# A change to a kernel

A Trainium2 kernel in raw Bass. Each change is traced through the code before it is run; then its result is given, and at the end why.

## The inputs

From the reference program:

~~~python
kernel_name = 'mk_flamingo_gated_d1_seqx_r8_f94d82'
~~~

The reference program's inputs, by name, type and shape:

~~~text
x: float32 [64, 128, 128]
ctx_1024: float32 [64, 77, 128]
g_xattn: float32 [1]
g_ffn: float32 [1]
L0_xattn_Wk: float32 [128, 128]
L0_xattn_Wq: float32 [128, 128]
L0_xattn_Wv: float32 [128, 128]
L0_ffn_sim_matrix: float32 [128, 16]
L0_ffn_gates: float32 [16]
L0_ffn_q_proj: float32 [16, 128, 128]
L0_ffn_k_proj: float32 [16, 128, 128]
L0_ffn_v_proj: float32 [16, 128, 128]
L0_ffn_o_proj: float32 [16, 128, 128]
~~~

## The kernel

This version passes the check below. Parts that the changes do not touch are left out, as marked.

~~~python
from contextlib import ExitStack
import concourse.bass as bass
from concourse import mybir
ALU = mybir.AluOpType
ACT = mybir.ActivationFunctionType
F32 = mybir.dt.float32
F16 = mybir.dt.float16
U32 = mybir.dt.uint32
I32 = mybir.dt.int32
AX_X = mybir.AxisListType.X
ABSMAX = bass.bass_isa.ReduceOp.absmax
P = 128
G = 4
Q, K, V, O = range(4)
EPS = 1e-5
X_UP = 4096.0
W_UP = 16384.0
Z_SLOTS = 4
SUM_SLOTS = 8
SUM_STEPS = 6
GATE_STEPS = 13
EXP_AT = 8
Z_LATE = {0: (10, 11), 1: (12, 13), 2: (14, 15)}
Z_EARLY = {8: (0,), 9: (1,), 10: (2, 3), 11: (4,), 12: (5, 6), 13: (7,), 14: (8,), 15: (9,)}
EARLY = 10
def flamingo_gated_moe_attention(nc, x, ctx_in, g_xattn, g_ffn, Wk, Wq, Wv, sim_matrix, gates,
                                 q_proj, k_proj, v_proj, o_proj, out):
    B, T, C = x.shape
    _, S, _ = ctx_in.shape
    E = sim_matrix.shape[1]
    assert T == P and C == P and E == 16 and B % G == 0
    NG = B // G
    N = G * P
    LOOP = (3, NG - 3)
    CHUNK = B // 4
    RSQRT_C = float(P) ** -0.5
    with ExitStack() as ctx:
        def sb(name, shape, dt=F32):
            return ctx.enter_context(nc.sbuf_tensor(name, shape, dt))
        def psum(name):
            return ctx.enter_context(nc.psum_tensor(name, [P, N], F32))
        def sem(name):
            return ctx.enter_context(nc.semaphore(name))
        x_all = sb("x_all", [P, B, C])
        ctx_g = sb("ctx_g", [S, G, C])
        w_hi = sb("w_hi", [P, 4, E, P], F16)
        w_lo = sb("w_lo", [P, 4, E, P], F16)
# ... lines 48 to 123 left out
        o_hi = sb("o_hi", [P, N], F16)
        o_lo = sb("o_lo", [P, N], F16)
        w_out = sb("w_out", [P, G, E])
        parts = sb("parts", [P, SUM_SLOTS, 4, P])
        acc_p = [psum("acc_q"), psum("acc_k"), psum("acc_v")]
        wb_p = psum("wb")
        y_p = [psum("y0"), psum("y1")]
# ... lines 131 to 136 left out
        out_stored = sem("out_stored")
# ... lines 138 to 198 left out
        oT_ps = sem("oT_ps")
        o_hi_done = sem("o_hi_done")
        o_lo_done = sem("o_lo_done")
        rsum_c_done = sem("rsum_c_done")
        rs_c_done = sem("rs_c_done")
        w_out_done = sem("w_out_done")
        y_ps = sem("y_ps")
        y_scaled = sem("y_scaled")
        sum_step = sem("sum_step")
        block = ctx.enter_context(nc.Block())
        def wait(eng, s, count):
            if not isinstance(count, int) or count > 0:
                eng.wait_ge(s, count)
        def plain(eng):
            eng.sem_inc(passed, 1)
        def cap(groups):
            return min(groups, NG) if isinstance(groups, int) else groups
        def has(g):
            return not isinstance(g, int) or 0 <= g < NG
        def passes(eng, body, loads=()):
            for i in range(-2, LOOP[0]):
                body(i)
            for load in loads:
                eng.wait_ge(load, 16)
            with eng.Fori(LOOP[0], LOOP[1]) as i:
                body(i)
            for i in range(LOOP[1], NG + 2):
                body(i)
        def z_work(i, s):
            late = [(i, e) for e in Z_LATE.get(s, ())] if has(i) else []
            return late + ([(i + 1, e) for e in Z_EARLY.get(s, ())] if has(i + 1) else [])
        def wait_low(eng, g, e):
            if e < EARLY:
                wait(eng, lo_pool, EARLY * g + e + 1)
            else:
                wait(eng, lo_dve, (E - EARLY) * g + e - EARLY + 1)
        def rows(t, g, b):
            return t[:, bass.ds(G * g + b, 1), :].rearrange("p a c -> p (a c)")
        def tok(b):
            return slice(b * P, (b + 1) * P)
        @block.sync
        def _(sp):
            x_v = x.rearrange("b n c -> n b c")
            c_v = ctx_in.rearrange("b s c -> s b c")
            sp.dma_start(x_all[:, 0:CHUNK, :], x_v[:, 0:CHUNK, :]).then_inc(x_in[0], 16)
            for dst, src in ((wq_sb, Wq), (wk_sb, Wk), (wv_sb, Wv), (sim_sb, sim_matrix)):
                sp.dma_start(dst[:], src).then_inc(small_in, 16)
            sp.dma_start(gx[:], g_xattn.partition_broadcast(P)).then_inc(small_in, 16)
            sp.dma_start(gf[:], g_ffn.partition_broadcast(P)).then_inc(small_in, 16)
            sp.dma_start(gates_b[:], gates.partition_broadcast(P)).then_inc(small_in, 16)
            sp.dma_start(ctx_g[:], c_v[:, 0:G, :]).then_inc(ctx_loaded, 16)
            for m, w in enumerate((q_proj, k_proj, v_proj, o_proj)):
                sp.dma_start(stage[:, m], w.rearrange("e c h -> c e h")).then_inc(proj_in[m], 16)
            for c in range(1, 4):
                sp.dma_start(x_all[:, c * CHUNK:(c + 1) * CHUNK, :],
                             x_v[:, c * CHUNK:(c + 1) * CHUNK, :]).then_inc(x_in[c], 16)
            o_v = out.rearrange("b n c -> n b c")
            def load_context(g):
                sp.wait_ge(ctxT_ps, g)
                sp.dma_start(ctx_g[:], c_v[:, bass.ds(G * g, G), :]).then_inc(ctx_loaded, 16)
            def store(g):
                sp.wait_ge(sum_step, G * SUM_STEPS * g + G * SUM_STEPS)
                sp.dma_start(o_v[:, bass.ds(G * g, G), :], x_all[:, bass.ds(G * g, G), :]).then_inc(out_stored, 16)
            for g in range(1, 5):
                load_context(g)
            with sp.Fori(5, NG) as g:
                load_context(g)
                store(g - 5)
            for g in range(NG - 5, NG):
                store(g)
            sp.wait_ge(out_stored, 16 * NG)
        @block.gpsimd
        def _(pool):
            nc.gpsimd.memset(ident[:], 0.0).then_inc(pool_set, 1)
            nc.gpsimd.memset(ident16[:], 0.0).then_inc(pool_set, 1)
            nc.gpsimd.memset(sel[:], 0.0).then_inc(pool_set, 1)
            nc.gpsimd.memset(ones[:], 1.0)
            nc.gpsimd.memset(minus_half[:], -0.5)
            nc.gpsimd.memset(plus_half[:], 0.5)
            nc.gpsimd.iota(iota_i[:], pattern=[[1, E]], base=0, channel_multiplier=0).then_inc(pool_set, 1)
            pool.wait_ge(pool_set, 4)
            for m in (ident, ident16):
                nc.gpsimd.affine_select(out=m[:], in_=m[:], compare_op=ALU.not_equal, fill=1.0, base=0,
                                        pattern=[[-1, P]], channel_multiplier=1)
            nc.gpsimd.affine_select(out=sel[:], in_=sel[:], compare_op=ALU.not_equal, fill=1.0, base=0,
                                    pattern=[[-1, E], [0, P]], channel_multiplier=1).then_inc(pool_set, 1)
            pool.wait_ge(pool_set, 5)
            nc.gpsimd.affine_select(out=sel[:], in_=sel[:], compare_op=ALU.not_equal, fill=1.0, base=-E,
                                    pattern=[[-1, E], [0, P]], channel_multiplier=1).then_inc(consts, 1)
            def setup_norms():
                pool.wait_ge(prep_dve, 3)
                nc.gpsimd.tensor_tensor(sim_nrm[:], sim_sq[:], plus_half[:], ALU.pow).then_inc(nrm_root, 1)
            def setup_max():
                pool.wait_ge(wmax_done, 4)
                nc.gpsimd.partition_all_reduce(wmax_all[:], wmax[:], P, ABSMAX).then_inc(wmax_shared, 1)
            def first_rstd(g):
                wait(pool, bn1_done, 2 * g + 2)
                plain(pool)
                nc.gpsimd.tensor_scalar(rstd1[:], mv1[:, :, 1], EPS, None, ALU.add).then_inc(rstd1_done, 1)
                wait(pool, rstd1_done, 2 * g + 1)
                nc.gpsimd.tensor_tensor(rstd1[:], rstd1[:], minus_half[:], ALU.pow).then_inc(rstd1_done, 1)
            def second_rstd(g):
                wait(pool, bn2_done, 2 * g + 2)
                plain(pool)
                nc.gpsimd.tensor_scalar(rstd2[:], mv2[:, :, 1], EPS, None, ALU.add)
                wait(pool, rnorm_done, g)
                plain(pool)
                nc.gpsimd.tensor_scalar(norm2[:], mv2[:, :, 1], float(C), None, ALU.mult).then_inc(rstd2_done, 1)
                wait(pool, rstd2_done, 2 * g + 1)
                nc.gpsimd.tensor_tensor(rstd2[:], rstd2[:], minus_half[:], ALU.pow).then_inc(rstd2_done, 1)
                nc.gpsimd.tensor_tensor(norm2[:], norm2[:], plus_half[:, 0:G], ALU.pow).then_inc(norm_step, 1)
                wait(pool, norm_step, 2 * g + 1)
                nc.gpsimd.tensor_tensor(norm2[:], norm2[:], rstd2[:], ALU.mult).then_inc(norm_step, 1)
            def body(i):
                g1, g2, gc, gd = i + 2, i + 1, i - 1, i - 2
                if isinstance(i, int) and i == -2:
                    first_rstd(0)
                def z_low(g, e):
                    wait(pool, z_hi_done, E * g + e + 1)
                    nc.gpsimd.tensor_tensor(z[:, 1, e, :], z_full[:, e % Z_SLOTS, :], z[:, 0, e, :],
                                            ALU.subtract).then_inc(lo_pool, 1)
                def sum_pairs(g, k):
                    b, q = divmod(k, E // 4)
                    slot = k % SUM_SLOTS
                    if k in (4, 8, 12):
                        sum_rest(g, b - 1)
                    if q % 2 == 1:
                        wait(pool, y_scaled, 4 * G * g + k + 1)
                        nc.gpsimd.tensor_tensor(parts[:, slot - 1], parts[:, slot - 1], parts[:, slot],
                                                ALU.add).then_inc(sum_step, 1)
                    if k == 4 * G - 1:
                        sum_rest(g, G - 1)
                def sum_rest(g, b):
                    first = 4 * b % SUM_SLOTS
                    n = SUM_STEPS * (G * g + b)
                    wait(pool, sum_step, n + 2)
                    nc.gpsimd.tensor_tensor(parts[:, first], parts[:, first], parts[:, first + 2],
                                            ALU.add).then_inc(sum_step, 1)
                    wait(pool, sum_step, n + 3)
                    nc.gpsimd.tensor_tensor(parts[:, first, 0:2], parts[:, first, 0:2], parts[:, first, 2:4],
                                            ALU.add).then_inc(sum_step, 1)
                    wait(pool, sum_step, n + 4)
                    nc.gpsimd.tensor_tensor(parts[:, first, 0], parts[:, first, 0], parts[:, first, 1],
                                            ALU.add).then_inc(sum_step, 1)
                    wait(pool, sum_step, n + 5)
                    plain(pool)
                    nc.gpsimd.tensor_tensor(rows(x_all, g, b), rows(x_all, g, b), parts[:, first, 0],
                                            ALU.add).then_inc(sum_step, 1)
                for s in range(E):
                    for g, e in z_work(i, s):
                        if e < EARLY:
                            z_low(g, e)
                    if s < 8 and has(gd):
                        sum_pairs(gd, 8 + s)
                    if s >= 9 and has(gc):
                        sum_pairs(gc, s - 9)
                    if s == 8 and has(gc):
                        wait(pool, rsum_c_done, gc + 1)
                        if isinstance(i, int):
                            pool.wait_ge(prep_dve, 6)
                        plain(pool)
                        nc.gpsimd.tensor_scalar(rs_c[:], rsum_c[:], out_scale[:], None,
                                                ALU.mult).then_inc(rs_c_done, 1)
                        wait(pool, rs_c_done, gc + 1)
                        wait(pool, y_scaled, 4 * G * gc)
                        plain(pool)
                        nc.gpsimd.tensor_tensor(w_out[:], w_all[:, bass.ds(G * gc, G), :],
                                                rs_c[:].unsqueeze(2).broadcast_to([P, G, E]),
                                                ALU.mult).then_inc(w_out_done, 1)
                    if s == 11 and has(g1 + 1):
                        first_rstd(g1 + 1)
                    if s == 4 and isinstance(i, int) and i == -2:
                        setup_norms()
                    if s == 13 and isinstance(i, int) and i == -2:
                        setup_max()
                if has(g1):
                    second_rstd(g1)
                if has(gc):
                    sum_pairs(gc, 7)
            passes(pool, body)
        @block.scalar
        def _(act):
            act.wait_ge(small_in, 16 * 7)
            nc.scalar.activation(tanh_x[:], gx[:], ACT.Tanh)
            nc.scalar.activation(tanh_f[:], gf[:], ACT.Tanh)
            nc.scalar.activation(sig[:], gates_b[:], ACT.Sigmoid).then_inc(tanh_done, 1)
            act.wait_ge(tanh_done, 1)
            act.wait_ge(prep_pe, 2)
            nc.scalar.activation(m_qk[:], acc_p[Q][:, 0:P], ACT.Copy)
            nc.scalar.activation(wvT[:], acc_p[K][:, 0:P], ACT.Copy, scale=tanh_x[:]).then_inc(tanh_done, 1)
            def weight_high(m):
                act.wait_ge(prep_dve, 5)
                nc.scalar.activation(w_hi[:, m], stage[:, m], ACT.Copy, scale=w_up[:, m:m + 1]).then_inc(hi_done, 1)
            def z_high(g, e):
                wait(act, z_full_done, E * g + e + 1)
                wait(act, expert_used, E * (g - 1) + e + 1)
                nc.scalar.activation(z[:, 0, e, :], z_full[:, e % Z_SLOTS, :], ACT.Copy).then_inc(z_hi_done, 1)
            def body(i):
                g1, g2, gc = i + 2, i + 1, i - 1
                for s in range(E):
                    if s == E - 1 and has(i):
                        wait(act, cscore_ps, i)
                        wait(act, v_ps, i)
                        for m, dst in enumerate((qT, kT, vT)):
                            wait(act, acc_ps[m], i + 1)
                            nc.scalar.activation(dst[:], acc_p[m][:], ACT.Copy,
                                                 scale=1.0 / (X_UP * W_UP)).then_inc(acc_sb[m], 1)
                    if s == 2 and has(gc):
                        wait(act, cmax_done, 2 * gc + 2)
                        wait(act, cpT_ps, gc)
# ... lines 409 to 416 left out
                    if s == 0 and has(gc):
                        wait(act, v_ps, gc + 1)
                        wait(act, oT_ps, gc)
                        nc.scalar.activation(v_sb[:].rearrange("p b h -> p (b h)"), m0[:],
                                             ACT.Copy).then_inc(v_tok_sb, 1)
                    if s == 2 and has(g2):
                        wait(act, x2T_ps, g2 + 1)
                        wait(act, z_full_done, E * g2)
                        nc.scalar.activation(x2T[:], m0[:], ACT.Copy, scale=X_UP).then_inc(x2T_sb, 1)
                    if s in (3, 6, 8, 10) and isinstance(i, int) and i == -1:
                        weight_high((3, 6, 8, 10).index(s))
                    if s == 3 and has(g1):
                        wait(act, xnT_ps, g1 + 1)
                        wait(act, qxT_ps, g1)
                        nc.scalar.activation(xnT[:], m1[:], ACT.Copy).then_inc(xnT_sb, 1)
                    if s == 5 and has(g2):
                        wait(act, gate_arg_done, g2 + 1)
                        nc.scalar.activation(gate_e[:], gate_arg[:], ACT.Exp).then_inc(gate_exp, 1)
                    if s == 5 and has(gc):
                        wait(act, cpT_ps, gc + 1)
                        wait(act, oT_ps, gc)
                        nc.scalar.activation(pcT[:], m1[:], ACT.Copy).then_inc(cpT_sb, 1)
                    if s == 6 and has(g1):
                        wait(act, qxT_ps, g1 + 1)
                        wait(act, xscore_ps, g1)
                        nc.scalar.activation(qxT[:], m0[:], ACT.Copy, scale=RSQRT_C).then_inc(qxT_sb, 1)
                        wait(act, ctxT_ps, g1 + 1)
                        wait(act, vx_ps, g1)
                        nc.scalar.activation(ctxT[:], m1[:, 0:G * S], ACT.Copy).then_inc(ctxT_sb, 1)
                    if s == 7 and has(g2):
                        wait(act, wT_ps, g2 + 1)
                        wait(act, wb_ps, E * g2)
                        nc.scalar.activation(w_splitT[:], m1[0:2 * E, 0:N // 2].bitcast(F16),
                                             ACT.Copy).then_inc(wT_sb, 1)
                    if s == 8 and has(gc):
                        wait(act, oT_ps, gc + 1)
                        wait(act, y_ps, 4 * G * gc)
                        nc.scalar.activation(o_hi[:], m0[:], ACT.Copy).then_inc(o_hi_done, 1)
                    if s == 9 and has(g1):
                        wait(act, xmax_done, g1 + 1)
# ... lines 457 to 461 left out
                                                        accum_out=sum_x[:, b:b + 1])
                        last.then_inc(xexp_done, 1)
                    if s == 10 and has(g1):
                        wait(act, vx_ps, g1 + 1)
                        wait(act, att_ps, g1)
                        nc.scalar.activation(vx[:], m0[0:S, :], ACT.Copy).then_inc(vx_sb, 1)
                    if s == 12 and has(g1):
                        wait(act, pxT_ps, g1 + 1)
                        nc.scalar.activation(pxT[:], m1[0:S, :], ACT.Copy).then_inc(pxT_sb, 1)
            passes(act, body)
        @block.vector
        def _(dve):
            def stats(g, src, bn, mv, done):
                plain(dve)
                for b in range(G):
                    last = nc.vector.bn_stats(bn[:, b, :], rows(src, g, b))
                last.then_inc(done, 1)
                wait(dve, done, 2 * g + 1)
                plain(dve)
                for b in range(G):
                    last = nc.vector.bn_aggr(mv[:, b, :], bn[:, b, :])
                last.then_inc(done, 1)
            def setup():
                dve.wait_ge(small_in, 16 * 7)
                nc.vector.tensor_tensor(sim_sq[:], sim_sb[:], sim_sb[:], ALU.mult).then_inc(prep_dve, 1)
                dve.wait_ge(consts, 1)
                nc.vector.tensor_copy(iota_f[:], iota_i[:]).then_inc(prep_dve, 1)
                dve.wait_ge(prep_pe, 3)
                nc.vector.tensor_copy(sim_sq[:], acc_p[V][:, 0:E]).then_inc(prep_dve, 1)
            def weight_max(m):
                dve.wait_ge(proj_in[m], 16)
                nc.vector.tensor_reduce(wmax[:, m:m + 1], stage[:, m].rearrange("p e h -> p (e h)"), AX_X,
                                        ALU.max, apply_absolute_value=True).then_inc(wmax_done, 1)
            def setup_weights():
                dve.wait_ge(nrm_root, 1)
                step = prep_chain
                nc.vector.tensor_scalar(sim_nrm[:], sim_nrm[:], 1e-12, None, ALU.max).then_inc(step, 1)
                dve.wait_ge(step, 1)
                nc.vector.reciprocal(sim_nrm[:], sim_nrm[:]).then_inc(step, 1)
                dve.wait_ge(step, 2)
                nc.vector.tensor_tensor(sn[:], sim_sb[:], sim_nrm[:], ALU.mult).then_inc(prep_dve, 1)
                dve.wait_ge(wmax_shared, 1)
                nc.vector.tensor_scalar(wmax_all[:], wmax_all[:], 2.0 ** -60, 2.0 ** 60, ALU.max,
                                        ALU.min).then_inc(step, 1)
                dve.wait_ge(step, 3)
                nc.vector.tensor_scalar(w_pow[:].bitcast(U32), wmax_all[:].bitcast(U32), 0x7F800000, None,
                                        ALU.bitwise_and).then_inc(step, 1)
                dve.wait_ge(step, 4)
                nc.vector.reciprocal(w_up[:], w_pow[:]).then_inc(step, 1)
                nc.vector.tensor_scalar(score_scale[:], w_pow[:, Q:Q + 1], w_pow[:, K:K + 1], RSQRT_C,
                                        ALU.mult, ALU.mult)
                nc.vector.tensor_scalar(out_scale[:], w_pow[:, V:V + 1], w_pow[:, O:O + 1], 1.0 / W_UP,
                                        ALU.mult, ALU.mult).then_inc(step, 1)
                dve.wait_ge(step, 6)
                nc.vector.tensor_scalar(w_up[:], w_up[:], W_UP, None, ALU.mult).then_inc(prep_dve, 1)
                dve.wait_ge(tanh_done, 1)
                nc.vector.tensor_scalar(out_scale[:], out_scale[:], tanh_f[:], None, ALU.mult).then_inc(prep_dve, 1)
            def weight_low(m):
                dve.wait_ge(hi_done, m + 1)
                nc.vector.scalar_tensor_tensor(
                    out=w_lo[:, m].rearrange("p e h -> p (e h)"), in0=stage[:, m].rearrange("p e h -> p (e h)"),
                    scalar=w_up[:, m:m + 1], in1=w_hi[:, m].rearrange("p e h -> p (e h)"),
                    op0=ALU.mult, op1=ALU.subtract).then_inc(lo_done, 1)
            def gate_logits(g):
                def link(ins, n):
                    ins.then_inc(gate_step, 1)
                    dve.wait_ge(gate_step, GATE_STEPS * g + n)
# ... lines 529 to 539 left out
                def link(ins, n):
                    ins.then_inc(gate_step, 1)
                    dve.wait_ge(gate_step, GATE_STEPS * g + n)
# ... lines 543 to 561 left out
                def link(ins, n):
                    ins.then_inc(gate_step, 1)
                    dve.wait_ge(gate_step, GATE_STEPS * g + n)
# ... lines 565 to 576 left out
            def z_scale(g, e):
                n = E * g + e
                wait(dve, wb_ps, n + 1)
                if e >= Z_SLOTS:
                    wait_low(dve, g, e - Z_SLOTS)
                else:
                    wait_low(dve, g - 1, E + e - Z_SLOTS)
                nc.vector.tensor_tensor(z_full[:, e % Z_SLOTS, :], wb_p[:], x2T[:],
                                        ALU.mult).then_inc(z_full_done, 1)
            def z_low(g, e):
                wait(dve, z_hi_done, E * g + e + 1)
                nc.vector.tensor_tensor(z[:, 1, e, :], z_full[:, e % Z_SLOTS, :], z[:, 0, e, :],
                                        ALU.subtract).then_inc(lo_dve, 1)
            def scale_outputs(g, k):
                b, q = divmod(k, E // 4)
                slot = k % SUM_SLOTS
                wait(dve, y_ps, 4 * G * g + k + 1)
                if k == 0:
                    wait(dve, w_out_done, g + 1)
                if q == 0:
                    wait(dve, sum_step, SUM_STEPS * (G * g + b - 1))
                nc.vector.tensor_tensor(parts[:, slot], y_p[k % 2][:].rearrange("p (e c) -> p e c", e=4),
                                        w_out[:, b, 4 * q:4 * q + 4].unsqueeze(2).broadcast_to([P, 4, P]),
                                        ALU.mult).then_inc(y_scaled, 1)
            def normed(g, dst, mv, rstd, done):
                for b in range(G):
                    last = nc.vector.tensor_scalar(dst[:, b, :], rows(x_all, g, b), mv[:, b, 0:1],
                                                   rstd[:, b:b + 1], ALU.subtract, ALU.mult)
                last.then_inc(done, 1)
            def first_stats(g):
                if isinstance(g, int):
                    dve.wait_ge(x_in[g * G // CHUNK], 16)
                wait(dve, rstd1_done, 2 * g)
                stats(g, x_all, bn1, mv1, bn1_done)
            def body(i):
                g1, g2, gc, gd = i + 2, i + 1, i - 1, i - 2
                first, second = isinstance(i, int) and i == -2, isinstance(i, int) and i == -1
                if first:
                    first_stats(0)
                    setup()
                for s in range(E):
                    zs = z_work(i, s)
                    for g, e in zs[:-1]:
                        z_scale(g, e)
                    if s < 8 and has(gd):
                        scale_outputs(gd, 8 + s)
                    if s >= 9 and has(gc):
                        scale_outputs(gc, s - 9)
                    if s == 2 and has(g1):
                        wait(dve, rstd1_done, 2 * g1 + 2)
                        wait(dve, xnT_ps, g1)
                        normed(g1, xn, mv1, rstd1, xn_done)
                    for g, e in zs[-1:]:
                        z_scale(g, e)
                    if s == 0 and has(g2):
                        wait(dve, rstd2_done, 2 * g2 + 2)
                        wait(dve, x2T_ps, g2)
                        normed(g2, x2, mv2, rstd2, x2_done)
                    if s == 1 and has(gc):
# ... lines 636 to 640 left out
                        nc.vector.tensor_scalar(nmax_c[:], nmax_c[:], score_scale[:], None,
                                                ALU.mult).then_inc(cmax_done, 1)
                    if s == 3 and has(g2):
                        wait(dve, norm_step, 2 * g2 + 2)
                        nc.vector.tensor_scalar(rnorm2[:], norm2[:], 1e-12, X_UP, ALU.max,
                                                ALU.mult).then_inc(rnorm_done, 1)
                        wait(dve, rnorm_done, g2 + 1)
                        nc.vector.reciprocal(rnorm2[:], rnorm2[:]).then_inc(rnorm_inv, 1)
# ... lines 649 to 659 left out
                    if s == 8 and has(gc):
                        wait(dve, o_hi_done, gc + 1)
                        nc.vector.tensor_tensor(o_lo[:], m0[:], o_hi[:], ALU.subtract).then_inc(o_lo_done, 1)
                    if s == 9 and has(g1):
                        wait(dve, xscore_ps, g1 + 1)
# ... lines 665 to 680 left out
                    if s == 15 and has(g1):
                        wait(dve, x1_done, g1 + 1)
                        wait(dve, norm_step, 2 * g1)
                        stats(g1, x_all, bn2, mv2, bn2_done)
                    for g, e in zs:
                        if e >= EARLY:
                            z_low(g, e)
                    if s in (2, 3, 10, 12) and first:
                        weight_max((2, 3, 10, 12).index(s))
                    if s == 15 and first:
                        setup_weights()
                    if s in (8, 10, 12, 14) and second:
                        weight_low((8, 10, 12, 14).index(s))
                if has(gc):
                    scale_outputs(gc, 7)
            passes(dve, body, x_in)
        @block.tensor
        def _(pe):
            pe.wait_ge(small_in, 16 * 7)
            pe.wait_ge(consts, 1)
            nc.tensor.matmul(acc_p[Q][:, 0:P], wq_sb[:], wk_sb[:], start=True, stop=True).then_inc(prep_pe, 1)
            nc.tensor.transpose(acc_p[K][:, 0:P], wv_sb[:], ident[:]).then_inc(prep_pe, 1)
            pe.wait_ge(prep_dve, 1)
            nc.tensor.matmul(acc_p[V][:, 0:E], ones[:], sim_sq[:], start=True, stop=True).then_inc(prep_pe, 1)
            def broadcast_weights(g, e):
                n = E * g + e
                if e == 0:
                    wait(pe, wT_sb, g + 1)
                wait(pe, z_full_done, n)
                nc.tensor.matmul(wb_p[:], sel[:, e, :], w_splitT[:], start=True, stop=True).then_inc(wb_ps, 1)
            def out_chunk(g, k):
                b, q = divmod(k, E // 4)
                if k == 0:
                    wait(pe, o_lo_done, g + 1)
                    if isinstance(g, int) and g == 0:
                        pe.wait_ge(lo_done, 4)
                wait(pe, y_scaled, 4 * G * g + k - 1)
                for n, (lhs, rhs) in enumerate(((o_hi, w_hi), (o_hi, w_lo), (o_lo, w_hi))):
                    last = nc.tensor.matmul(y_p[k % 2][:], lhs[:, tok(b)],
                                            rhs[:, O, 4 * q:4 * q + 4, :].rearrange("p e h -> p (e h)"),
                                            start=(n == 0), stop=(n == 2))
                last.then_inc(y_ps, 1)
            def body(i):
                g1, g2, gc, gd = i + 2, i + 1, i - 1, i - 2
                for s in range(E):
                    zs = z_work(i, s)
                    if has(i):
                        if isinstance(i, int) and i == 0 and s == 0:
                            pe.wait_ge(lo_done, 3)
                        wait_low(pe, i, s)
                        for m in (Q, K, V):
                            if s == 0:
                                wait(pe, acc_sb[m], i)
                            for n, (w, half) in enumerate(((w_hi, 0), (w_lo, 0), (w_hi, 1))):
                                last = nc.tensor.matmul(acc_p[m][:], w[:, m, s, :], z[:, half, s, :],
                                                        start=(s == 0 and n == 0), stop=(s == E - 1 and n == 2))
                            if s == E - 1:
# ... lines 738 to 740 left out
                                    broadcast_weights(g, e)
                        if s < E - 1:
                            last.then_inc(expert_used, 1)
                        else:
                            pe.sem_inc(expert_used, 1)
                    else:
                        for g, e in zs[:-1]:
                            broadcast_weights(g, e)
                    if s < 8 and has(gd):
                        out_chunk(gd, 8 + s)
                    if s >= 9 and has(gc):
                        out_chunk(gc, s - 9)
                    for g, e in zs[-1:]:
                        broadcast_weights(g, e)
                    if s == 0 and has(gc):
                        wait(pe, acc_sb[V], gc + 1)
                        wait(pe, x1_done, cap(i + 2))
                        if isinstance(i, int):
                            wait(pe, o_lo_done, gc)
                        for b in range(G):
                            last = nc.tensor.transpose(m0[:, tok(b)], vT[:, tok(b)], ident[:])
                        last.then_inc(v_ps, 1)
                    if s == 1 and has(gc):
# ... lines 764 to 795 left out
                    if s == 6 and has(g1):
# ... lines 797 to 799 left out
                        if not (isinstance(i, int) and i == -2):
                            wait(pe, gate_step, GATE_STEPS * (i + 1) + 1)
                        nc.tensor.matmul(m0[:], m_qk[:], xnT[:], start=True, stop=True).then_inc(qxT_ps, 1)
                        wait(pe, ctx_loaded, 16 * g1 + 16)
                        wait(pe, cpT_sb, cap(i))
# ... lines 805 to 835 left out
                    if s == 10 and has(g1):
                        wait(pe, o_lo_done, cap(i))
                        for b in range(G):
                            last = nc.tensor.matmul(m0[0:S, tok(b)], ctxT[:, b * S:(b + 1) * S], wvT[:],
                                                    start=True, stop=True)
                        last.then_inc(vx_ps, 1)
                    if s == 12 and has(g1):
                        wait(pe, xexp_done, g1 + 1)
                        for b in range(G):
                            last = nc.tensor.transpose(m1[0:S, tok(b)], px[:, b, :], ident[:])
                        last.then_inc(pxT_ps, 1)
                    if s == 14 and has(g1):
                        wait(pe, pxT_sb, g1 + 1)
                        wait(pe, vx_sb, g1 + 1)
                        for b in range(G):
                            last = nc.tensor.matmul(m0[:, tok(b)], pxT[:, tok(b)], vx[:, tok(b)],
                                                    start=True, stop=True)
                        last.then_inc(att_ps, 1)
                if has(gc):
                    out_chunk(gc, 7)
            passes(pe, body)
_INS = ['x', 'ctx_1024', 'g_xattn', 'g_ffn', 'L0_xattn_Wk', 'L0_xattn_Wq', 'L0_xattn_Wv', 'L0_ffn_sim_matrix',
        'L0_ffn_gates', 'L0_ffn_q_proj', 'L0_ffn_k_proj', 'L0_ffn_v_proj', 'L0_ffn_o_proj']
def kernel(**inputs):
    import numpy as _np
    import concourse.bacc as _bacc
    from concourse import mybir as _mybir
    from concourse.bass_utils import run_bass_kernel_spmd as _run
    nc = _bacc.Bacc("TRN2", target_bir_lowering=False, num_devices=1)
    arrays, args = {}, []
    for name in _INS:
        a = _np.ascontiguousarray(inputs[name])
        arrays[f"in_{name}_dram"] = a
        args.append(nc.dram_tensor(f"in_{name}_dram", a.shape, _mybir.dt.from_np(a.dtype), kind="ExternalInput").ap())
    out = nc.dram_tensor("out_dram", arrays["in_x_dram"].shape, _mybir.dt.float32, kind="ExternalOutput").ap()
# ... lines 871 to 874 left out
~~~

## The check

Each version is built for the chip and then run in the instruction-level simulator with its race detector on. The run must end, and the outputs must be finite and agree with the reference within bounds. A version can fail by a data race, a semaphore race, a deadlock, NaN or inf, wrong values, a read of memory that it has not written, or a refusal by the build. The simulator fills memory that was never written with NaN and refuses most reads of bytes that still belong to an earlier tile. The race detector takes semaphore waits and drains, with what follows from them, as order. Queue order serves between TensorE's matmuls and transposes, except in the row-tile case below; on another engine it does not order a compute instruction's write after an earlier compute instruction's read, whatever the distance. It also counts as data races, when nothing orders them, two engines on one PSUM bank and 32-partition quadrant, reads included; two matmuls from different row tiles of one tiling mode into one bank and quadrant; and two Pool instructions in which different Q7 cores both read or both write the same 16 partitions, the cores being counted from each operand's start partition. A wait on an engine's compute instruction covers its earlier compute instructions. Most reads of SBUF or PSUM bytes last written under another tensor's name are refused, padding included.

## Change 1, to the kernel above

~~~diff
--- before.py
+++ after.py
@@ -205,6 +205,8 @@
         y_ps = sem("y_ps")
         y_scaled = sem("y_scaled")
         sum_step = sem("sum_step")
+        end_scaled = sem("end_scaled")
+        end_step = sem("end_step")
         block = ctx.enter_context(nc.Block())
         def wait(eng, s, count):
             if not isinstance(count, int) or count > 0:
@@ -227,6 +229,9 @@
         def z_work(i, s):
             late = [(i, e) for e in Z_LATE.get(s, ())] if has(i) else []
             return late + ([(i + 1, e) for e in Z_EARLY.get(s, ())] if has(i + 1) else [])
+        END = [(NG - 2, 2), (NG - 1, 0), (NG - 1, 2)]
+        END_SCALED = 4 * G * (NG - 2) + 2 * 4
+        END_SUMMED = G * (NG - 2) + 2
         def wait_low(eng, g, e):
             if e < EARLY:
                 wait(eng, lo_pool, EARLY * g + e + 1)
@@ -264,9 +269,15 @@
             with sp.Fori(5, NG) as g:
                 load_context(g)
                 store(g - 5)
-            for g in range(NG - 5, NG):
+            for g in range(NG - 5, NG - 2):
                 store(g)
-            sp.wait_ge(out_stored, 16 * NG)
+            for p, (g, b) in enumerate(END):
+                sp.wait_ge(sum_step, SUM_STEPS * (END_SUMMED + p + 1))
+                sp.wait_ge(end_step, SUM_STEPS * (p + 1))
+                first = G * g if p == 0 else G * g + b
+                sp.dma_start(o_v[:, first:G * g + b + 2, :],
+                             x_all[:, first:G * g + b + 2, :]).then_inc(out_stored, 16)
+            sp.wait_ge(out_stored, 16 * (NG + 1))
         @block.gpsimd
         def _(pool):
             nc.gpsimd.memset(ident[:], 0.0).then_inc(pool_set, 1)
@@ -321,16 +332,14 @@
                     b, q = divmod(k, E // 4)
                     slot = k % SUM_SLOTS
                     if k in (4, 8, 12):
-                        sum_rest(g, b - 1)
+                        sum_rest(g, b - 1, 4 * (b - 1) % SUM_SLOTS, SUM_STEPS * (G * g + b - 1))
                     if q % 2 == 1:
                         wait(pool, y_scaled, 4 * G * g + k + 1)
                         nc.gpsimd.tensor_tensor(parts[:, slot - 1], parts[:, slot - 1], parts[:, slot],
                                                 ALU.add).then_inc(sum_step, 1)
                     if k == 4 * G - 1:
-                        sum_rest(g, G - 1)
-                def sum_rest(g, b):
-                    first = 4 * b % SUM_SLOTS
-                    n = SUM_STEPS * (G * g + b)
+                        sum_rest(g, b, 4 * b % SUM_SLOTS, SUM_STEPS * (G * g + b))
+                def sum_rest(g, b, first, n):
                     wait(pool, sum_step, n + 2)
                     nc.gpsimd.tensor_tensor(parts[:, first], parts[:, first], parts[:, first + 2],
                                             ALU.add).then_inc(sum_step, 1)
@@ -344,14 +353,30 @@
                     plain(pool)
                     nc.gpsimd.tensor_tensor(rows(x_all, g, b), rows(x_all, g, b), parts[:, first, 0],
                                             ALU.add).then_inc(sum_step, 1)
+                end = isinstance(i, int) and i >= NG
+                def end_sum(pair, n):
+                    g, b = END[pair]
+                    done = SUM_STEPS * (END_SUMMED + pair)
+                    if n in (2, 6):
+                        pool.wait_ge(y_scaled, END_SCALED + 4 * pair + n // 2 + 1)
+                        nc.gpsimd.tensor_tensor(parts[:, n // 2 - 1], parts[:, n // 2 - 1], parts[:, n // 2],
+                                                ALU.add).then_inc(sum_step, 1)
+                    if n == 7:
+                        sum_rest(g, b, 0, done)
                 for s in range(E):
                     for g, e in z_work(i, s):
                         if e < EARLY:
                             z_low(g, e)
                     if s < 8 and has(gd):
-                        sum_pairs(gd, 8 + s)
+                        if end:
+                            end_sum(END.index((gd, 2)), s)
+                        else:
+                            sum_pairs(gd, 8 + s)
                     if s >= 9 and has(gc):
-                        sum_pairs(gc, s - 9)
+                        if end:
+                            end_sum(END.index((gc, 0)), s - 9)
+                        else:
+                            sum_pairs(gc, s - 9)
                     if s == 8 and has(gc):
                         wait(pool, rsum_c_done, gc + 1)
                         if isinstance(i, int):
@@ -360,7 +385,11 @@
                         nc.gpsimd.tensor_scalar(rs_c[:], rsum_c[:], out_scale[:], None,
                                                 ALU.mult).then_inc(rs_c_done, 1)
                         wait(pool, rs_c_done, gc + 1)
-                        wait(pool, y_scaled, 4 * G * gc)
+                        if end:
+                            pool.wait_ge(y_scaled, END_SCALED + 4)
+                            pool.wait_ge(end_scaled, 4)
+                        else:
+                            wait(pool, y_scaled, 4 * G * gc)
                         plain(pool)
                         nc.gpsimd.tensor_tensor(w_out[:], w_all[:, bass.ds(G * gc, G), :],
                                                 rs_c[:].unsqueeze(2).broadcast_to([P, G, E]),
@@ -373,7 +402,9 @@
                         setup_max()
                 if has(g1):
                     second_rstd(g1)
-                if has(gc):
+                if has(gc) and end:
+                    end_sum(END.index((gc, 0)), 7)
+                elif has(gc):
                     sum_pairs(gc, 7)
             passes(pool, body)
         @block.scalar
@@ -393,9 +424,29 @@
                 wait(act, z_full_done, E * g + e + 1)
                 wait(act, expert_used, E * (g - 1) + e + 1)
                 nc.scalar.activation(z[:, 0, e, :], z_full[:, e % Z_SLOTS, :], ACT.Copy).then_inc(z_hi_done, 1)
+            def end_scale(pair, n):
+                if n % 2 == 0:
+                    return
+                g, b = END[pair]
+                q = n // 2
+                act.wait_ge(y_ps, 4 * G * g + 4 * b + n + 1)
+                if n == 1:
+                    act.wait_ge(w_out_done, g + 1)
+                    if pair == 0:
+                        act.wait_ge(sum_step, SUM_STEPS * (G * g + 2))
+                    else:
+                        act.wait_ge(end_step, SUM_STEPS * pair)
+                for j in range(4):
+                    last = nc.scalar.activation(parts[:, 4 + q, j, :], y_p[1][:, tok(j)], ACT.Copy,
+                                                scale=w_out[:, b + 1, 4 * q + j:4 * q + j + 1])
+                last.then_inc(end_scaled, 1)
             def body(i):
                 g1, g2, gc = i + 2, i + 1, i - 1
                 for s in range(E):
+                    if isinstance(i, int) and i >= NG and s < 8:
+                        end_scale(END.index((i - 2, 2)), s)
+                    if isinstance(i, int) and i == NG and s >= 9:
+                        end_scale(END.index((gc, 0)), s - 9)
                     if s == E - 1 and has(i):
                         wait(act, cscore_ps, i)
                         wait(act, v_ps, i)
@@ -468,6 +519,8 @@
                     if s == 12 and has(g1):
                         wait(act, pxT_ps, g1 + 1)
                         nc.scalar.activation(pxT[:], m1[0:S, :], ACT.Copy).then_inc(pxT_sb, 1)
+                if isinstance(i, int) and i == NG:
+                    end_scale(END.index((gc, 0)), 7)
             passes(act, body)
         @block.vector
         def _(dve):
@@ -598,6 +651,34 @@
                 nc.vector.tensor_tensor(parts[:, slot], y_p[k % 2][:].rearrange("p (e c) -> p e c", e=4),
                                         w_out[:, b, 4 * q:4 * q + 4].unsqueeze(2).broadcast_to([P, 4, P]),
                                         ALU.mult).then_inc(y_scaled, 1)
+            def end_outputs(pair, n):
+                g, b = END[pair]
+                q = n // 2
+                if n % 2 == 0:
+                    dve.wait_ge(y_ps, 4 * G * g + 4 * b + n + 1)
+                    if n == 0:
+                        dve.wait_ge(w_out_done, g + 1)
+                        dve.wait_ge(sum_step, SUM_STEPS * (END_SUMMED + pair if pair else END_SUMMED - 1))
+                    nc.vector.tensor_tensor(parts[:, q], y_p[0][:].rearrange("p (e c) -> p e c", e=4),
+                                            w_out[:, b, 4 * q:4 * q + 4].unsqueeze(2).broadcast_to([P, 4, P]),
+                                            ALU.mult).then_inc(y_scaled, 1)
+                if n in (5, 7):
+                    k = 4 if n == 5 else 6
+                    dve.wait_ge(end_scaled, 4 * pair + k - 2)
+                    nc.vector.tensor_tensor(parts[:, k], parts[:, k], parts[:, k + 1], ALU.add).then_inc(end_step, 1)
+                if n == 7:
+                    done = SUM_STEPS * pair
+                    dve.wait_ge(end_step, done + 2)
+                    nc.vector.tensor_tensor(parts[:, 4], parts[:, 4], parts[:, 6], ALU.add).then_inc(end_step, 1)
+                    dve.wait_ge(end_step, done + 3)
+                    nc.vector.tensor_tensor(parts[:, 4, 0:2], parts[:, 4, 0:2], parts[:, 4, 2:4],
+                                            ALU.add).then_inc(end_step, 1)
+                    dve.wait_ge(end_step, done + 4)
+                    nc.vector.tensor_tensor(parts[:, 4, 0], parts[:, 4, 0], parts[:, 4, 1],
+                                            ALU.add).then_inc(end_step, 1)
+                    dve.wait_ge(end_step, done + 5)
+                    nc.vector.tensor_tensor(rows(x_all, g, b + 1), rows(x_all, g, b + 1), parts[:, 4, 0],
+                                            ALU.add).then_inc(end_step, 1)
             def normed(g, dst, mv, rstd, done):
                 for b in range(G):
                     last = nc.vector.tensor_scalar(dst[:, b, :], rows(x_all, g, b), mv[:, b, 0:1],
@@ -611,6 +692,7 @@
             def body(i):
                 g1, g2, gc, gd = i + 2, i + 1, i - 1, i - 2
                 first, second = isinstance(i, int) and i == -2, isinstance(i, int) and i == -1
+                end = isinstance(i, int) and i >= NG
                 if first:
                     first_stats(0)
                     setup()
@@ -619,9 +701,15 @@
                     for g, e in zs[:-1]:
                         z_scale(g, e)
                     if s < 8 and has(gd):
-                        scale_outputs(gd, 8 + s)
+                        if end:
+                            end_outputs(END.index((gd, 2)), s)
+                        else:
+                            scale_outputs(gd, 8 + s)
                     if s >= 9 and has(gc):
-                        scale_outputs(gc, s - 9)
+                        if end:
+                            end_outputs(END.index((gc, 0)), s - 9)
+                        else:
+                            scale_outputs(gc, s - 9)
                     if s == 2 and has(g1):
                         wait(dve, rstd1_done, 2 * g1 + 2)
                         wait(dve, xnT_ps, g1)
@@ -691,7 +779,9 @@
                         setup_weights()
                     if s in (8, 10, 12, 14) and second:
                         weight_low((8, 10, 12, 14).index(s))
-                if has(gc):
+                if has(gc) and end:
+                    end_outputs(END.index((gc, 0)), 7)
+                elif has(gc):
                     scale_outputs(gc, 7)
             passes(dve, body, x_in)
         @block.tensor
@@ -720,8 +810,25 @@
                                             rhs[:, O, 4 * q:4 * q + 4, :].rearrange("p e h -> p (e h)"),
                                             start=(n == 0), stop=(n == 2))
                 last.then_inc(y_ps, 1)
+            def end_chunk(pair, n):
+                g, b = END[pair]
+                q = n // 2
+                if b == 0 and n == 0:
+                    pe.wait_ge(o_lo_done, g + 1)
+                if n % 2 == 0:
+                    pe.wait_ge(y_scaled, END_SCALED + 4 * pair + q)
+                elif pair == 0 and n == 1:
+                    pe.wait_ge(y_scaled, END_SCALED)
+                else:
+                    pe.wait_ge(end_scaled, 4 * pair + q)
+                for m, (lhs, rhs) in enumerate(((o_hi, w_hi), (o_hi, w_lo), (o_lo, w_hi))):
+                    last = nc.tensor.matmul(y_p[n % 2][:], lhs[:, tok(b + n % 2)],
+                                            rhs[:, O, 4 * q:4 * q + 4, :].rearrange("p e h -> p (e h)"),
+                                            start=(m == 0), stop=(m == 2))
+                last.then_inc(y_ps, 1)
             def body(i):
                 g1, g2, gc, gd = i + 2, i + 1, i - 1, i - 2
+                end = isinstance(i, int) and i >= NG
                 for s in range(E):
                     zs = z_work(i, s)
                     if has(i):
@@ -747,9 +854,15 @@
                         for g, e in zs[:-1]:
                             broadcast_weights(g, e)
                     if s < 8 and has(gd):
-                        out_chunk(gd, 8 + s)
+                        if end:
+                            end_chunk(END.index((gd, 2)), s)
+                        else:
+                            out_chunk(gd, 8 + s)
                     if s >= 9 and has(gc):
-                        out_chunk(gc, s - 9)
+                        if end:
+                            end_chunk(END.index((gc, 0)), s - 9)
+                        else:
+                            out_chunk(gc, s - 9)
                     for g, e in zs[-1:]:
                         broadcast_weights(g, e)
                     if s == 0 and has(gc):
@@ -851,7 +964,9 @@
                             last = nc.tensor.matmul(m0[:, tok(b)], pxT[:, tok(b)], vx[:, tok(b)],
                                                     start=True, stop=True)
                         last.then_inc(att_ps, 1)
-                if has(gc):
+                if has(gc) and end:
+                    end_chunk(END.index((gc, 0)), 7)
+                elif has(gc):
                     out_chunk(gc, 7)
             passes(pe, body)
 _INS = ['x', 'ctx_1024', 'g_xattn', 'g_ffn', 'L0_xattn_Wk', 'L0_xattn_Wq', 'L0_xattn_Wv', 'L0_ffn_sim_matrix',
~~~

### Trace

1. Hunks in diff order.
- Semaphores `end_scaled`, `end_step` are added.
- Constants: `END = [(NG-2,2),(NG-1,0),(NG-1,2)]`, `END_SCALED = 16(NG-2)+8`, `END_SUMMED = 4(NG-2)+2`.
- SP: `store` now covers groups up to NG-3. Three pair stores follow, gated on `sum_step` and `end_step`, and the final wait is `16*(NG+1)`.
- Pool: `sum_rest(g, b, first, n)` takes slot and base count as arguments. `end_sum(pair, n)` replaces `sum_pairs` when `i >= NG`, and the w_out gate changes.
- ACT: `end_scale` reads `y_p[1]` and `w_out`, writes `parts[:, 4..7]`, increments `end_scaled`.
- DVE: `end_outputs` reads `y_p[0]`, writes `parts[:, 0..3]`, increments `y_scaled`, then sums `parts[:, 4..7]` into x_all with `end_step`.
- PE: `end_chunk` alternates two batches between `y_p[0]` and `y_p[1]`.

2. Which trips take the new path? The tail of `passes` runs i = NG-3 .. NG+1, and `end` holds for i = NG and NG+1. At i = NG, gd = NG-2 gives pair 0 at s = 0..7, and gc = NG-1 gives pair 1 at s = 9..15 (n = 0..6) plus n = 7 after the loop. At i = NG+1, gd = NG-1 gives pair 2, and gc = NG fails `has`. `END.index` finds every tuple asked for. A symbolic i makes `end` false, so the loop body keeps its old path.

3. The handover at i = NG-1 stays on the old path with gc = NG-2: k = 0..6 at s = 9..15, then k = 7 after the loop. DVE increments `y_scaled` once for each, so the count afterwards is 16(NG-2)+8, which is `END_SCALED`. That constant is right. PE `end_chunk(0, 0)` waits for exactly it, and n = 1 waits for the same value, so both y banks have been read by then.

4. Is `END_SUMMED` equally right? It claims 4(NG-2)+2 batches are fully summed at the handover, six increments of `sum_step` each. Six per batch are two pair sums from `if q % 2 == 1:` and four from `sum_rest`. For group NG-2, write base S = 24(NG-2), the count when group NG-3 is finished (its last `sum_rest` comes at k = 15, i = NG-1, s = 7). Pool then does:
- k = 1 and k = 3: S+1, S+2 (batch 0 pairs).
- k = 4: `if k in (4, 8, 12): sum_rest(g, b - 1, ...)` with b = 1, so batch 0 finishes: S+6.
- k = 5 and k = 7: S+7, S+8 (batch 1 pairs).
- k = 7 is not in (4, 8, 12), and `if k == 4 * G - 1` needs 15.

The count at the handover is S+8, whereas 6*END_SUMMED = S+12. The remaining four steps of batch 1 belonged to `sum_pairs(gd, 8)`.

5. Does the new path do batch 1's four steps? At i = NG, s = 0, Pool takes `end_sum(0, 0)`. Its body acts only at `if n in (2, 6):` and `if n == 7:`, and at n = 7 it calls `sum_rest(g, b, 0, done)` with b = 2. Nothing calls `sum_rest` for (NG-2, 1) any more. The pool block is printed in full, so no hidden line supplies it. No other printed engine increments `sum_step`: DVE uses `end_step`, ACT uses `end_scaled`.

6. Who waits for the missing steps? ACT's `end_scale(0, 1)` at i = NG, s = 1 runs `act.wait_ge(sum_step, SUM_STEPS * (G * g + 2))` with g = NG-2, a need of S+12. It protects `parts[:, 4..7]`, where batch 1's rows still lie. Can Pool reach S+12 without ACT?
- DVE n = 0 waits for `sum_step` 6*(END_SUMMED-1) = S+6, already met, and for y_ps; it lifts `y_scaled` to END_SCALED+1.
- PE n = 1 fills `y_p[1]`; n = 2 waits for END_SCALED+1 and passes; DVE n = 2 lifts the count to END_SCALED+2.
- Pool n = 2 waits for END_SCALED+2, adds slots 0 and 1: S+9.
- PE n = 3 waits for `end_scaled` >= 1, which only ACT raises. PE stops there.
- DVE n = 4 waits for the y_ps of chunk n = 4, which PE never reaches.
- Pool n = 6 waits for END_SCALED+4, which DVE cannot give.

7. The cycle is therefore closed: ACT needs `sum_step` S+12, Pool holds S+9, Pool's next increment needs DVE, DVE needs PE, PE needs ACT. Even were Pool to reach n = 7, `sum_rest` would wait for `done + 2` = S+14 and find S+10. SP's first pair store, which wants 6*(END_SUMMED+1), also never comes. With no runtime branch involved, this holds on every schedule.

8. Could another fault appear earlier? DVE's write to `parts[:, 0]` follows S+6, which covers batch 0's last read of slots 0..3. PE's write to each y bank follows the DVE read through `y_scaled`. DVE reading `y_p[0]` and PE writing `y_p[1]` use separate PSUM tensors, each a full 2 KiB bank. Those few accesses before the stop are ordered.

9. Is a build refusal likely? ACT reads fp32 PSUM and writes fp32 SBUF with a `[P, 1]` scale, which the Trainium skill allows for ScalarE. DVE takes one PSUM tensor input per instruction, within the limit. Pool touches no PSUM. Two more semaphores are a small addition to the 256 on the core, of which some are reserved; the full list is partly left out.

10. Are the new semaphores raced? `end_scaled` has ACT alone as producer and `end_step` DVE alone, so no two producers meet one wait.

11. Weighing: the lost `sum_rest(NG-2, 1)` stops the run at i = NG before any output of the last pairs exists. Wrong values for batch 1 would follow only if the waits could pass, and they cannot. The forecast is a hang, with ACT held on `sum_step` and PE, DVE, Pool and SP held behind it.

Verdict before the run: it deadlocks (chance of passing: 3 in 100).

### Result

The version deadlocked.

~~~text
DeadlockException: Deadlock detected!
simulate(): machine quiescent with 33 timeline(s) still parked — deadlock:
  core 0 I-118: parked on SemWait { wait: SyncWait { sync_type: semaphore, id: 184, ant_name: Some("sum_step"), wait_mode: sem_ge_imm, wait_value: Some(354), wait_reg: None }, receive_overhead_ns: 0 }
  core 0 I-1700: parked on SemWait { wait: SyncWait { sync_type: semaphore, id: 184, ant_name: Some("sum_step"), wait_mode: sem_ge_imm, wait_value: Some(348), wait_reg: None }, receive_overhead_ns: 8 }
  core 0 I-3475: parked on SemWait { wait: SyncWait { sync_type: semaphore, id: 182, ant_name: Some("y_ps"), wait_mode: sem_ge_imm, wait_value: Some(237), wait_reg: None }, receive_overhead_ns: 7 }
  core 0 I-5972: parked on SemWait { wait: SyncWait { sync_type: semaphore, id: 185, ant_name: Some("end_scaled"), wait_mode: sem_ge_imm, wait_value: Some(1), wait_reg: None }, receive_overhead_ns: 29 }
[cut]
~~~

## Trying a fix

Step 5 found it: no call sums batch 1 of group NG-2. The printed waits fit NG = 16: ACT's sum_step 348 is S+12, SP's 354 is 6*(END_SUMMED+1), DVE's y_ps 237 is chunk n = 4, PE's end_scaled 1 is n = 3. Pool must supply four steps first.

~~~diff
--- before.py
+++ after.py
@@ -358,4 +358,6 @@
                     g, b = END[pair]
                     done = SUM_STEPS * (END_SUMMED + pair)
+                    if pair == 0 and n == 0:
+                        sum_rest(g, 1, 4, done - SUM_STEPS)
                     if n in (2, 6):
                         pool.wait_ge(y_scaled, END_SCALED + 4 * pair + n // 2 + 1)
~~~

The added call starts at S+6, waits for S+8, which the handover supplies, and ends at S+12, freeing slots 4 to 7 for ACT. Pair 0 then counts S+13, S+14 and ends at S+18, matching SP's 354 and the DVE wait of pair 1. The later pairs each add six steps to sum_step and six to end_step. The risk is a cycle through left-out lines at i = NG, or an ordering fault on the new ACT path that the stop had hidden. Chance of passing: 88 in 100.

The patched version passed the check.

The run confirms that `sum_step` reaches every count asked of it, and that the left-out lines at trip NG close no cycle and the new ACT path is ordered in the simulator; the patched version was not run on a chip. The patch cures the fault, as the missing steps are really done. It adds no wait beyond those of `sum_rest` and gives up nothing of the change. The call could also stand before Pool's loop over s in trip NG. In the forecast, "starts at S+6" is the base passed as n; the count there is already S+8.

## Why change 1 failed

A semaphore wait needs its increments, and a constant such as `END_SUMMED` supplies none. The rule is the code's own. Before the change, `if k in (4, 8, 12):` finished batch 1 at k = 8, the first chunk of the next trip, which still took `sum_pairs`. A chip would hang too, since the Trainium skill names unsatisfiable semaphore waits as a cause of hangs (not run).

The trace in hindsight. The forecast was right. Steps 4 to 7 decided it, and they hold: the count at the handover, the missing call for batch 1 and the closed cycle. The deadlock settles that the build accepts the kernel and that the run reaches this stop. Neither it nor the trace reaches the accesses after the stop; the pass of the patched version shows that they are ordered in the simulator and that the outputs agree with the reference within bounds.

To carry over. When the last trips of a pipelined loop move to a new path, list the work that the old path defers to those trips, and check that the semaphore count assumed at the handover is reached.
